# A change to a kernel

A Trainium2 kernel in raw Bass for eight cores. Each change is traced through the code before it is run; then its result is given, and at the end why.

## The inputs

The reference program's inputs, by name, type and shape, before any split over the cores:

~~~text
x: float32 [4, 1024, 512]
ctx_1024: float32 [4, 1024, 512]
L0_attn_Wq: float32 [512, 512]
L0_attn_Wk: float32 [512, 512]
L0_attn_Wv: float32 [512, 512]
L0_attn_Wo: float32 [512, 512]
L0_attn_bo: float32 [512]
L0_xattn_wq: float32 [512, 512]
L0_xattn_wk: float32 [512, 512]
L0_xattn_wv: float32 [512, 512]
L0_xattn_wo: float32 [512, 512]
L0_ffn_kernel: float32 [512, 512]
L0_ffn_bias: float32 [512]
L0_ffn_a: float32 [512, 16]
L0_ffn_b: float32 [16, 512]
~~~

## The kernel

This version passes the check below. Parts that the changes do not touch are left out, as marked.

~~~python
from contextlib import ExitStack
import numpy as np
import concourse.bass as bass
from concourse import mybir
F32 = mybir.dt.float32
F32R = mybir.dt.float32r
BF16 = mybir.dt.bfloat16
ALU = mybir.AluOpType
ACT = mybir.ActivationFunctionType
RED = bass.bass_isa.ReduceOp
AX = mybir.AxisListType.X
P = 128
D = 512
C = D // P
HEADS = 16
HD = D // HEADS
EPS = 1e-5
MASKED = -1.0e30
def mm3(pe, out, lhsT, rhs, first, last):
    (lh, ll), (rh, rl) = lhsT, rhs
    pe.matmul(out, lh, rh, start=first, stop=False)
    pe.matmul(out, lh, rl, start=False, stop=False)
    return pe.matmul(out, ll, rh, start=False, stop=last)
def transposes(pe, bank, src, ident):
    for i, s in enumerate(src):
        last = pe.transpose(bank[:, i * P:(i + 1) * P], s, ident)
    return last
def decoder(nc, x, cxT, Wq, Wk, WvT, Wo, bo, wqT, wkT, wvT, woT, w, bias, aT, b, ident_in, masks_in, out):
    N = x.shape[0]
    OWN = cxT.shape[1]
    T, TQ = N // P, OWN // P
    HALF = OWN // 2
    H = 4
    SCALE_LIN = float(1.0 / np.sqrt(np.float32(HD))) / D
    RANK = aT.shape[0]
    ROUND = 1.5 * 2.0 ** 23
    PAIRS = OWN // P
    R = P // 2
    U = R // 8
    NU = 2 * U
    K = 3 * HD
    FIRST = U + 2
    LAG = 2
    PT = U
    SCALE = float(np.float32(1.0) / np.sqrt(np.float32(HD)))
    qk = nc.dram_tensor("qk", (2, 2, D, OWN), F32, kind="Internal").ap()
    vd = nc.dram_tensor("vd", (OWN, D), F32, kind="Internal").ap()
    nmd = nc.dram_tensor("nmd", (2, 2, HEADS, U, 8), F32, kind="Internal").ap()
# ... lines 49 to 51 left out
    def sb(name, shape, dt=F32, at=ctx):
        used[at] = used.get(at, 0) + int(np.prod(shape[1:])) * (2 if dt is BF16 else 4)
        return at.enter_context(nc.sbuf_tensor(name, shape, dt))
    def pair(name, shape, at=ctx):
        return sb(name + "_hi", shape, F32R, at), sb(name + "_lo", shape, F32R, at)
    def sem(name):
        return nc.alloc_semaphore(name)
    def sems(name, n):
        return [sem(f"{name}{i}") for i in range(n)]
    with ctx:
        ps = ctx.enter_context(nc.psum_tensor("psum", [P, 8, 512], F32))
        xt = sb("xt", [P, TQ, D])
        h = sb("h", [P, H, D])
        eq = sb("eq", [P, 2, D])
        ident, identr, identb = sb("ident", [P, P]), sb("identr", [P, P], F32R), sb("identb", [P, P], BF16)
        bob = sb("bob", [P, D])
        maskf = [sb(f"maskf{i}", [P, HEADS, 8]) for i in range(2)]
        mask = [sb(f"mask{i}", [P, HEADS, 8], BF16) for i in range(2)]
        aTs, bs = sb("aT", [RANK, D]), sb("b", [RANK, D])
        bn, mv, rstd = sb("bn", [P, H, 6]), sb("mv", [P, H, 2]), sb("rstd", [P, H])
        power, spare, ones = sb("power", [P, 1]), sb("spare", [P, 1]), sb("ones", [P, HD])
        nmq, smq, rsq = (sb(n, [P, TQ]) for n in ("nmq", "smq", "rsq"))
        nmk, smk, rsk = (sb(n, [P, C]) for n in ("nmk", "smk", "rsk"))
        top, topall, step, inv = (sb(n, [P, 1]) for n in ("top", "topall", "step", "inv"))
        mx = sb("mx", [P, NU])
        nm = [sb(f"nm{i}", [P, P], F32R) for i in range(2)]
        nmt = [sb(f"nmt{i}", [2 * U, P], F32R) for i in range(2)]
        def over(*users):
            got, size = [], 0
            for user in users[:-1]:
                with ExitStack() as at:
                    got.append(user(at))
                    size = max(size, used[at])
            before = used[ctx]
            got.append(users[-1](ctx))
            if (rest := size - (used[ctx] - before)) > 0:
                sb(f"rest{before}", [P, rest // 4])
            return got
        xo, cT_hi, hT3 = over(
            lambda at: sb("xo", [P, T - TQ, D], F32, at),
            lambda at: sb("cT_hi", [P, C, OWN], F32R, at),
# ... lines 93 to 118 left out
        hT2 = M
        wq, (vt, oT, avs, o) = over(
            lambda at: pair("wq", [P, C, D], at),
            lambda at: ([sb(f"vt{i}", [P, NU, HD], F32, at) for i in range(PAIRS)], pair("oT", [P, C, P], at),
                        sb("avs", [P, C * R], F32, at), sb("o", [P, C, R], F32, at)))
# ... lines 124 to 127 left out
        qs, ks = [qs0, qs1, qs2, qs3], [ks0, ks1] + ks23
        wvl, wff = wq, wk
        wvT_s, wo_s = [a[:, :, :] for a in wk], [a[:, :, :] for a in qT]
        raw0, qg = over(lambda at: sb("raw0", [P, C, D], F32, at), lambda at: sb("qg", [P, NU, P], F32R, at))
        raw1, kg = over(lambda at: sb("raw1", [P, C, D], F32, at), lambda at: sb("kg", [P, NU, P], F32R, at))
        rows = [xt[:, t, :] for t in range(TQ)] + [xo[:, t, :] for t in range(T - TQ)]
        raw_q, raw_k = ek[:, :, 0:D], ek[:, :, D:2 * D]
        av = ps[:, 6, 0:256].rearrange("p (c r) -> p c r", c=C)
        av_s = avs[:, :].rearrange("p (c r) -> p c r", c=C)
        misc = ps[:, 7, :]
        den = misc[:, 0:C * R].rearrange("p (c r) -> p c r", c=C)
        den_last = ps[:, 0, 0:C * R].rearrange("p (c r) -> p c r", c=C)
        ld_id, ld_c, ld_vo, ld_x, ld_w = sem("ld_id"), sem("ld_c"), sems("ld_vo", C), sems("ld_x", T), sems("ld_w", 2)
        ld_ct, ld_xk, ld_xv, ld_xq, ld_xo, ld_f = (sem(n) for n in ("ld_ct", "ld_xk", "ld_xv", "ld_xq", "ld_xo", "ld_f"))
        ld_bb = sem("ld_bb")
        setup, setup_pool = sem("setup"), sem("setup_pool")
        vo_hi, v_lo, o_lo_w = sem("vo_hi"), sem("v_lo"), sem("o_lo_w")
        vo_pe, vow_hi, vow_lo = sem("vo_pe"), sem("vow_hi"), sem("vow_lo")
        w_hi, wq_lo, wq_lo_rest, wk_lo, wk_lo_rest = (
            sem(n) for n in ("w_hi", "wq_lo", "wq_lo_rest", "wk_lo", "wk_lo_rest"))
        ct_hi, ct_lo, ct_lo_rest, xv_lo_rest = sem("ct_hi"), sem("ct_lo"), sem("ct_lo_rest"), sem("xv_lo_rest")
        xk_hi, xk_lo, xv_hi, xv_lo, xq_hi, xq_lo, xo_hi, xo_lo = (
            sem(n) for n in ("xk_hi", "xk_lo", "xv_hi", "xv_lo", "xq_hi", "xq_lo", "xo_hi", "xo_lo"))
        bn_ready, var_eps, var_ready, rstd_ready, h_ready = (sem(n) for n in ("bn", "ve", "var", "rstd", "h_ready"))
        hn_hi, hn_lo, xb_done = sem("hn_hi"), sem("hn_lo"), sem("xb")
        hT_pe, hT_hi, hT_lo = sem("hT_pe"), sem("hT_hi"), sem("hT_lo")
        q_pe, q_max, q_exp = sem("q_pe"), sem("q_max"), sem("q_exp")
        qT_pe, qT_hi, qT_lo = sem("qT_pe"), sem("qT_hi"), sem("qT_lo")
        k_pe, k_max, k_exp = sem("k_pe"), sem("k_max"), sem("k_exp")
        kn_pe, kn_hi, kn_lo = sem("kn_pe"), sem("kn_hi"), sem("kn_lo")
        M_pe, M_hi, M_lo = sem("M_pe"), sem("M_hi"), sem("M_lo")
        rq_ready, rk_ready, c_scale = sem("rq"), sem("rk"), sem("c_scale")
        c_pe, c_hi, c_done = sem("c_pe"), sem("c_hi"), sem("c_done")
        o_pe, x1_done = sem("o_pe"), sem("x1_done")
        kp_pe, kp_hi, kp_lo, st_k = sem("kp_pe"), sem("kp_hi"), sem("kp_lo"), sems("st_k", 2)
        vp_pe, vp_out, st_v = sem("vp_pe"), sem("vp_out"), sems("st_v", TQ)
        qp_pe, qp_hi, qp_lo, st_q = sem("qp_pe"), sem("qp_hi"), sem("qp_lo"), sems("st_q", PAIRS)
        top_ready, all_ready, q_step, lora, ffn_whole, ffn_hi, ffn_lo = (
            sem(n) for n in ("top_r", "all_r", "q_step", "lora", "ffn_whole", "ffn_hi", "ffn_lo"))
        ld_ks, ld_qs, ld_v = sems("ld_ks", PAIRS), sems("ld_qs", PAIRS), sems("ld_v", PAIRS)
        g_pe, g_max = sem("g_pe"), sem("g_max")
        nm_hi, nm_lo, nm_pe, nm_t, nm_st = (sem(n) for n in ("nm_hi", "nm_lo", "nm_pe", "nm_t", "nm_st"))
        nm_ld = sems("nm_ld", 2)
        qg_done, kg_done = sem("qg_done"), sem("kg_done")
        t_pe, t_exp, a_pe = sem("t_pe"), sem("t_exp"), sem("a_pe")
# ... lines 173 to 179 left out
        def probs(k):
            w = R - 8 * (k % U)
            wide = R if w > R // 2 else R // 2
            return pt[k % PT][:, 0:HEADS * wide].rearrange("p (c r) -> p c r", c=HEADS)[:, :, 0:w]
        def parts(w):
            return [slice(0, 8), slice(8, 16)] if w > R // 2 else [slice(0, 16)]
        def banks(n, w):
            flat = ps[:, n:n + (2 if w > R // 2 else 1), :].rearrange("p a n -> p (a n)")
            return flat.rearrange("p (c r) -> p c r", c=HEADS)[:, :, 0:w]
        def scores(k):
            return banks(3 * (k % 2), 8 * (k % U + 1))
        def shifted(k):
            w = R - 8 * (k % U)
            return banks(3 * (k % 2) + (1 if w > R // 2 else 2), w)
        def turn_bank(n):
            return n % 2 if n < T else 2 + n % 2 if n < T + 2 else 4 + n % T if n < T + TQ else 4 if n == T + TQ + PAIRS - 2 else 7
        def qT_bank(t):
            return 5 + 2 * (t % 2)
        VO_ORDER = (1, 3, 0, 2)
        def k_banks(dc):
            n = (4, 6, 2, 4)[dc]
            return ps[:, n:n + 2, :]
        def halves(t):
            return (slice(0, D // 2), slice(D // 2, D)) if t == TQ - 1 else (slice(0, D),)
        def feed_bank(t, i):
            return ps[:, (3, 7, 1, 2)[t] + 3 * i, :]
        def y_bank(p):
            return ps[:, 7 if p < PAIRS - 1 else 3, :]
        def turned(n):
            if n < T:
                return [a[:, :, n * P:(n + 1) * P] for a in hT_v]
            if n < T + TQ:
                return [a[:, :, (n - T) * P:(n - T + 1) * P] for a in hT2]
            return [a[:, :, :] for a in hT3[n % 2]]
        sides = [("key", 0), ("low", 0), ("low", 1), ("low", 2), ("low", 3), ("key", 1), ("key", 2), ("key", 3)]
        def side(kind, i):
            return sides.index((kind, i)) % 2
        def val_bank(t):
            return (6, 7, 2, 5)[t]
        def q_bank(half, two):
            return ps[:, ((4, 5), (7, 6))[half][two], :].rearrange("p (c n) -> p c n", c=2)
        def first_chunks(eng, g, hl, q):
            quad = slice(HD * q, HD * (q + 1))
            eng.dma_start(qs[0][HD * g:HD * (g + 1), :, :].rearrange("d (c q) r -> d c q r", q=4)[:, :, q, :].bitcast(F32),
                          qres[hl][quad, :, 0:P].bitcast(F32)).then_inc(ld_qs[0], 16)
        @block.sync
        def _(sp):
            def load_vo(c):
                sp.dma_start(raw0[:, c, :], WvT[c * P:(c + 1) * P, :]).then_inc(ld_vo[c], 16)
                sp.dma_start(raw1[:, c, :], Wo[c * P:(c + 1) * P, :]).then_inc(ld_vo[c], 16)
            def load_x(t):
                sp.dma_start(rows[t], x[t * P:(t + 1) * P, :]).then_inc(ld_x[t], 16)
            def load_whole(dst, src, done):
                sp.dma_start(dst, src.rearrange("(c p) n -> p c n", p=P)).then_inc(done, 16)
# ... lines 234 to 240 left out
            load_x(2)
            load_whole(raw_q, Wq, ld_w[0])
            for t in range(3, T):
                load_x(t)
            load_whole(raw_k, Wk, ld_w[1])
            sp.dma_start(bob[:, :], bo.partition_broadcast(P)).then_inc(ld_c, 16)
            for i in range(2):
# ... lines 248 to 262 left out
            def store_k(g):
                sp.wait_ge(kp_lo, g + 1)
                for hl in range(2):
                    sp.dma_start(qk[1, hl, g * P:(g + 1) * P, :], kres[g % 2][hl][:, :].bitcast(F32)).then_inc(st_k[g % 2], 16)
            def store_q(p):
                sp.wait_ge(qp_lo, 2 * (p // 2 + 1))
                own = slice(p % 2 * P, (p % 2 + 1) * P)
                for hl in range(2):
                    sp.dma_start(qk[0, hl].rearrange("(c p) r -> p c r", p=P)[:, :, p * P:(p + 1) * P],
                                 qres[hl][:, :, own].bitcast(F32)).then_inc(st_q[p], 16)
            def store_v(t):
                sp.wait_ge(vp_out, t + 1)
                sp.dma_start(vd[t * P:(t + 1) * P, :], vals[:, t % 2, :]).then_inc(st_v[t], 16)
            def load_chunks(i, p):
                dst, done = ((qs, ld_qs), (ks, ld_ks))[i]
                for g in range(3):
                    hl = (0, 0, 1)[g] if i == 0 else (0, 1, 0)[g]
                    sp.dma_start(dst[p][HD * g:HD * (g + 1), :, :].bitcast(F32),
                                 qk[i, hl].rearrange("(c d) r -> d c r", d=HD)[:, :, p * P:(p + 1) * P]
                                 ).then_inc(done[p], 16)
            store_v(0)
            store_v(1)
            sp.wait_ge(xb_done, TQ)
            sp.dma_start(bob[:, :], bias.partition_broadcast(P)).then_inc(ld_bb, 16)
            store_k(0)
            sp.wait_ge(xq_lo, 1)
# ... lines 289 to 308 left out
            def maxima(p, hd):
                sp.wait_ge(nm_t, 2 * p + (hd + 1))
                if p > 0:
                    sp.wait_ge(nm_ld[hd], 16 * p)
                for hl in range(2):
                    sp.dma_start(nmd[hd, hl].rearrange("c u r -> u c r"), nmt[hd][U * hl:U * (hl + 1), :].bitcast(F32)
                                 .rearrange("u (c r) -> u c r", c=HEADS)).then_inc(nm_st, 16)
                sp.wait_ge(nm_st, 64 * p + 32 * (hd + 1))
                sp.dma_start(qs[p][K:K + 2, :, R * hd:R * (hd + 1)].bitcast(F32),
                             nmd[hd].rearrange("l c u r -> l c (u r)")).then_inc(nm_ld[hd], 16)
            def store_y(t):
                for i, cols in enumerate(halves(t)):
                    sp.wait_ge(f_done, t + 1 + i)
                    sp.dma_start(out[t * P:(t + 1) * P, cols], rows[t][:, cols]).then_inc(st_y[t], 16)
            def load_v(p):
                sp.dma_start(vt[p][:, :, :], vf[p * P * HEADS:(p + 1) * P * HEADS, :].rearrange(
                    "(t p) e -> p t e", p=P)).then_inc(ld_v[p], 16)
# ... lines 326 to 339 left out
            maxima(1, 1)
            load_chunks(1, 3)
            load_v(2)
            maxima(2, 0)
            load_v(3)
            for p in range(2, PAIRS):
                maxima(p, 1)
                if p + 1 < PAIRS:
                    maxima(p + 1, 0)
            for t in range(TQ):
                store_y(t)
            for t in range(TQ):
                sp.wait_ge(st_y[t], 16 * len(halves(t)))
        @block.gpsimd
        def _(pool):
            pool.memset(power[:, :], -0.5).then_inc(setup_pool, 1)
            pool.memset(ones[:, :], 1.0).then_inc(setup_pool, 1)
            pool.wait_ge(setup_pool, 2)
            def root(n):
                pool.wait_ge(var_ready, n + 1)
                pool.tensor_tensor(rstd[:, n % H:n % H + 1], mv[:, n % H, 1:2], power[:, :], ALU.pow
                                   ).then_inc(rstd_ready, 1)
            def low_wo(c):
                pool.wait_ge(vo_hi, 2 * c + 2)
                pool.tensor_tensor(wo_s[1][:, c, :], raw1[:, c, :], wo_s[0][:, c, :], ALU.subtract).then_inc(o_lo_w, 1)
            def low_wq(c):
                pool.wait_ge(w_hi, 1)
                pool.tensor_tensor(wq[1][:, c, :], raw_q[:, c, :], wq[0][:, c, :], ALU.subtract).then_inc(wq_lo, 1)
            def low_wk(c):
                pool.wait_ge(w_hi, 2)
                pool.tensor_tensor(wk[1][:, c, :], raw_k[:, c, :], wk[0][:, c, :], ALU.subtract).then_inc(wk_lo, 1)
            def low_rows(t):
                pool.wait_ge(hn_hi, t + 1)
                pool.tensor_tensor(hn[1][:, t, :], h[:, t % H, :], hn[0][:, t, :], ALU.subtract).then_inc(hn_lo, 1)
            def low_whole(dst, src, hi, done):
                pool.wait_ge(hi, 1)
                pool.tensor_tensor(dst[1], src, dst[0], ALU.subtract).then_inc(done, 1)
            low_wo(0)
            root(0)
            low_wo(1)
            root(1)
            low_wo(2)
            low_wo(3)
            root(2)
            low_rows(0)
            low_rows(1)
            root(3)
            low_wq(0)
            low_wq(1)
            root(4)
            low_rows(2)
            root(5)
            for t in range(3, T):
                low_rows(t)
                if t + 3 < T:
                    root(t + 3)
                if t - 3 < 3:
                    low_wk(t - 3)
            low_whole([a[:, 0:2, :] for a in cT], raw0[:, 0:2, :], ct_hi, ct_lo)
            low_whole([a[:, 0:2, :] for a in wvl], raw0[:, 0:2, :], xv_hi, xv_lo)
            pool.wait_ge(ld_c, 80)
            pool.wait_ge(h_ready, TQ)
            for t in range(TQ):
                pool.tensor_tensor(rows[t], rows[t], bob[:, :], ALU.add).then_inc(xb_done, 1)
            low_whole([a[:, :, :] for a in wk], raw1[:, :, :], xk_hi, xk_lo)
            pool.wait_ge(top_ready, 1)
            pool.partition_all_reduce(topall[:, :], top[:, :], P, RED.max).then_inc(all_ready, 1)
            low_whole(xq, raw1[:, :, :], xq_hi, xq_lo)
            root(T)
            root(T + 1)
# ... lines 410 to 431 left out
            def last_bias(t):
                pool.wait_ge(h_ready, T + TQ + t + 1)
                pool.tensor_tensor(rows[t], rows[t], bob[:, :], ALU.add).then_inc(xb2_done, 1)
            pool.wait_ge(ld_bb, 16)
            for p in range(PAIRS):
                for k in range(NU):
                    if p < PAIRS - 1:
                        unit(p, k)
                    if p > 0 and k == U + 2:
                        root(T + TQ + p - 1)
                    if p > 0 and k == U + 4:
                        last_bias(p - 1)
            root(T + TQ + TQ - 1)
            last_bias(TQ - 1)
        @block.vector
        def _(v):
            def stats(n, src):
                v.bn_stats(bn[:, n % H, :], src).then_inc(bn_ready, 1)
                v.wait_ge(bn_ready, n + 1)
                v.memset(spare[:, :], 0.0)
                v.bn_aggr(mv[:, n % H, :], bn[:, n % H, :]).then_inc(var_eps, 1)
                v.wait_ge(var_eps, n + 1)
                v.tensor_scalar(mv[:, n % H, 1:2], mv[:, n % H, 1:2], EPS, None, ALU.add).then_inc(var_ready, 1)
            def layernorm(n, src):
                if H <= n < T + H:
                    v.wait_ge(hn_lo, n - H + 1)
                v.wait_ge(rstd_ready, n + 1)
                v.tensor_scalar(h[:, n % H, :], src, mv[:, n % H, 0:1], rstd[:, n % H:n % H + 1],
                                ALU.subtract, ALU.mult).then_inc(h_ready, 1)
            def first_stats(t):
                v.wait_ge(ld_x[t], 16)
                stats(t, rows[t])
            def first_norm(t):
                layernorm(t, rows[t])
            def turn_low(n):
                v.wait_ge(hT_hi, n + 1)
                bank = ps[:, turn_bank(n), :].rearrange("p (c n) -> p c n", c=C)
                v.tensor_tensor(turned(n)[1], bank, turned(n)[0], ALU.subtract).then_inc(hT_lo, 1)
            def low_wv(c):
                v.wait_ge(vo_hi, 2 * c + 1)
                v.tensor_tensor(wvT_s[1][:, c, :], raw0[:, c, :], wvT_s[0][:, c, :], ALU.subtract).then_inc(v_lo, 1)
            low_wv(0)
            first_stats(0)
            low_wv(1)
            first_norm(0)
            first_stats(1)
            low_wv(2)
            low_wv(3)
            first_norm(1)
            first_stats(2)
            turn_low(0)
            first_norm(2)
            first_stats(3)
            v.wait_ge(w_hi, 1)
            v.tensor_tensor(wq[1][:, 2:C, :], raw_q[:, 2:C, :], wq[0][:, 2:C, :], ALU.subtract).then_inc(wq_lo_rest, 1)
            first_norm(3)
            turn_low(1)
            first_stats(4)
            turn_low(2)
            first_norm(4)
            first_stats(5)
            def q_max_of(t):
                v.wait_ge(q_pe, t + 1)
                v.tensor_reduce(nmq[:, t:t + 1], ps[:, 2 + t % 2, :], AX, ALU.max, negate=True).then_inc(q_max, 1)
            def qT_low(t):
                v.wait_ge(qT_hi, t + 1)
                bank = ps[:, qT_bank(t), :].rearrange("p (c n) -> p c n", c=C)
                v.tensor_tensor(qT[1][:, :, t * P:(t + 1) * P], bank, qT[0][:, :, t * P:(t + 1) * P],
                                ALU.subtract).then_inc(qT_lo, 1)
            for i in range(3, T):
                turn_low(i)
                if i + 2 < T:
                    first_norm(i + 2)
                if i + 3 < T:
                    first_stats(i + 3)
                if i - 3 < TQ:
                    q_max_of(i - 3)
                if i in (3, 4):
                    for f in ((1, 3), (0, 2))[i - 3]:
                        v.wait_ge(vow_hi, VO_ORDER.index(f) + 1)
                        v.tensor_tensor(wvo[1][:, f, :], ps[:, 4 + f, :], wvo[0][:, f, :], ALU.subtract).then_inc(vow_lo, 1)
                if i == 5:
                    v.wait_ge(w_hi, 2)
                    v.tensor_tensor(wk[1][:, 3:C, :], raw_k[:, 3:C, :], wk[0][:, 3:C, :], ALU.subtract).then_inc(wk_lo_rest, 1)
                if 0 <= i - 5:
                    qT_low(i - 5)
            def low_rest(dst, hi, done):
                v.wait_ge(hi, 1)
                v.tensor_tensor(dst[1][:, 2:C, :], raw0[:, 2:C, :], dst[0][:, 2:C, :], ALU.subtract).then_inc(done, 1)
            def k_max_of(dc):
                v.wait_ge(k_pe, dc + 1)
                v.tensor_reduce(nmk[:, dc:dc + 1], k_banks(dc), mybir.AxisListType.XY, ALU.max,
                                negate=True).then_inc(k_max, 1)
# ... lines 525 to 534 left out
            for hd in range(2):
                v.tensor_scalar(nm[hd][:, :], ident[:, :], 0.0, None, ALU.mult).then_inc(setup, 1)
            k_max_of(2)
            low_rest(wvl, xv_hi, xv_lo_rest)
            k_max_of(3)
            flat = raw0[:, :, :].rearrange("p c n -> p (c n)")
            def link(ins, n):
                ins.then_inc(q_step, 1)
                v.wait_ge(q_step, n)
            def quantize(i):
                if i == 0:
                    v.wait_ge(all_ready, 1)
                    link(v.tensor_scalar(step[:, :], topall[:, :], float(np.float32(1.0) / np.float32(7.0)), None,
                                         ALU.mult), 1)
                    link(v.reciprocal(inv[:, :], step[:, :]), 2)
                elif i == 1:
                    link(v.tensor_scalar(flat, flat, inv[:, :], ROUND, ALU.mult, ALU.add), 3)
                elif i == 2:
                    link(v.tensor_scalar(flat, flat, ROUND, 7.0, ALU.subtract, ALU.min), 4)
                else:
                    link(v.tensor_scalar(flat, flat, -8.0, None, ALU.max), 5)
            for t in range(T):
                v.wait_ge(kn_hi, t + 1)
                v.tensor_tensor(k_v[1][:, t, :], ps[:, t % 2, :], k_v[0][:, t, :], ALU.subtract).then_inc(kn_lo, 1)
                if t == 0:
# ... lines 560 to 563 left out
                    v.wait_ge(rk_ready, 1)
                    v.tensor_scalar(rsk[:, :], rsk[:, :], SCALE_LIN, None, ALU.mult).then_inc(c_scale, 1)
                if t == 3:
                    v.wait_ge(ld_f, 16)
# ... lines 568 to 573 left out
            def k_low(g):
                v.wait_ge(kp_hi, g + 1)
                v.tensor_tensor(kres[g % 2][1][:, :], ps[:, side("key", g), :], kres[g % 2][0][:, :], ALU.subtract
                                ).then_inc(kp_lo, 1)
            def dequantize(c):
                v.wait_ge(lora, c + 1)
                v.scalar_tensor_tensor(out=raw0[:, c, :], in0=raw0[:, c, :], scalar=step[:, 0:1],
                                       in1=ps[:, side("low", c), :], op0=ALU.mult, op1=ALU.add).then_inc(ffn_whole, 1)
            k_low(0)
            v.wait_ge(c_scale, 1)
            for dc in range(C):
                dequantize(dc)
                v.wait_ge(c_hi, dc + 1)
                v.scalar_tensor_tensor(out=c_v[1][:, dc, :], in0=ps[:, 6 + dc % 2, :], scalar=rsk[:, dc:dc + 1],
                                       in1=c_v[0][:, dc, :], op0=ALU.mult, op1=ALU.subtract).then_inc(c_done, 1)
            k_low(1)
            def first_residual(t):
                v.wait_ge(o_pe, t + 1)
                v.scalar_tensor_tensor(out=rows[t], in0=ps[:, 6 + t % 2, :], scalar=rsq[:, t:t + 1], in1=rows[t],
                                       op0=ALU.mult, op1=ALU.add).then_inc(x1_done, 1)
            def own_stats(t):
                v.wait_ge(x1_done, t + 1)
                stats(T + t, rows[t])
            def own_norm(t):
                layernorm(T + t, rows[t])
            def q_low(half, two):
                v.wait_ge(qp_hi, 2 * half + two + 1)
                own = slice(2 * two, 2 * two + 2)
                v.tensor_tensor(qres[1][:, own, :], q_bank(half, two), qres[0][:, own, :], ALU.subtract
                                ).then_inc(qp_lo, 1)
# ... lines 604 to 610 left out
            own_norm(1)
            turn_low(T)
            k_low(2)
            turn_low(T + 1)
            k_low(3)
            for two in range(2):
# ... lines 617 to 623 left out
            def first_pass(p, k):
                v.wait_ge(g_pe, p * NU + (k + 1))
                v.tensor_reduce(mx[:, k:k + 1], scores(k), mybir.AxisListType.XY, ALU.max,
                                negate=True).then_inc(g_max, 1)
            def negate(p, hd):
                v.wait_ge(g_max, p * NU + U * (hd + 1))
                if p > 0:
                    v.wait_ge(nm_pe, 2 * p + (hd - 1))
                m = mx[:, U * hd:U * (hd + 1)]
                v.tensor_copy(nm[hd][:, 0:U], m).then_inc(nm_hi, 1)
                v.wait_ge(nm_hi, 2 * p + (hd + 1))
                v.tensor_tensor(nm[hd][:, U:2 * U], m, nm[hd][:, 0:U], ALU.subtract).then_inc(nm_lo, 1)
            def invert(p, hd, half):
                v.wait_ge(den_pe, 2 * p + (hd + 1))
                own = slice(C // 2 * half, C // 2 * (half + 1))
                v.reciprocal(o[:, own, :], den[:, own, :]).then_inc(rec_done, 1)
            def normalize(p, hd):
                v.wait_ge(o_out, 2 * p + (hd + 1))
                v.wait_ge(rec_done, 2 * (2 * p + (hd + 1)))
                v.tensor_tensor(o[:, :, :], av_s, o[:, :, :], ALU.mult).then_inc(on_done, 1)
            def normalize_last():
                n = 2 * PAIRS
# ... lines 646 to 648 left out
                for c in range(C + 2):
# ... lines 650 to 653 left out
                    if 1 <= c <= C:
                        v.wait_ge(rec_done, 2 * (n - 1) + c)
                        v.tensor_tensor(o[:, c - 1, :], av_s[:, c - 1, :], o[:, c - 1, :], ALU.mult).then_inc(on_done, 1)
                    if c >= 2:
                        v.wait_ge(oh_hi, n + c - 2)
                        v.tensor_tensor(oT[1][:, c - 2, own], o[:, c - 2, :], oT[0][:, c - 2, own], ALU.subtract
                                        ).then_inc(oh_lo, 1)
            def first_sum(p, hd):
                k = U * hd
                v.wait_ge(t_exp, p * NU + k + 2)
                v.wait_ge(den_pe, 2 * p + (hd - 1))
                v.wait_ge(s_two, 2 * p + hd)
                v.tensor_tensor(total[hd][:, :, 8:R], probs(k)[:, :, 8:R], probs(k + 1), ALU.add).then_inc(s_two, 1)
            def more_sum(i):
                at = 8 * i
                v.wait_ge(t_exp, (PAIRS - 1) * NU + i + 1)
                if i > 2:
                    v.wait_ge(s_add_last, i - 2)
                else:
                    v.wait_ge(s_two, 2 * PAIRS - 1)
                out_ = total[0][:, :, at:R]
                v.tensor_tensor(out_, out_, probs(i), ALU.add).then_inc(s_add_last, 1)
            def low(p, hd):
                v.wait_ge(oh_hi, 2 * p + (hd + 1))
                own = slice(R * hd, R * (hd + 1))
                v.tensor_tensor(oT[1][:, :, own], o[:, :, :], oT[0][:, :, own], ALU.subtract).then_inc(oh_lo, 1)
            def output(p):
                v.wait_ge(y_pe, p + 1)
                v.tensor_tensor(rows[p], y_bank(p), rows[p], ALU.add).then_inc(y_done, 1)
            def last_stats(t):
                v.wait_ge(y_done, t + 1)
                stats(T + TQ + t, rows[t])
            def last_norm(t):
                layernorm(T + TQ + t, rows[t])
            def last_residual(t):
                v.wait_ge(xb2_done, t + 1)
                for i, cols in enumerate(halves(t)):
                    v.wait_ge(f_pe, t + 1 + i)
                    v.tensor_tensor(rows[t][:, cols], feed_bank(t, i)[:, cols], rows[t][:, cols], ALU.add).then_inc(f_done, 1)
            def turn(p, more):
                for slot in range(FIRST, FIRST + NU):
# ... lines 695 to 707 left out
                    if slot == NU + 3 and more == 0:
                        normalize_last()
                        last_residual(1)
                        turn_low(T + TQ + PAIRS - 2)
                    elif slot in (U + 3, NU + 3):
                        invert(p, slot // U - 1, 0)
# ... lines 714 to 718 left out
                    if p > 0:
# ... lines 720 to 723 left out
                        if slot == NU and more > 0:
                            turn_low(T + TQ + p - 1)
                        if slot == NU + 5 and more == 1:
                            last_residual(0)
            for k in range(NU):
                first_pass(0, k)
                if k in (1, 2):
                    turn_low(T + 1 + k)
                if k == U:
                    negate(0, 0)
# ... lines 734 to 743 left out
            last_stats(TQ - 1)
            last_norm(TQ - 1)
            turn_low(T + TQ + TQ - 1)
            last_residual(2)
            last_residual(TQ - 1)
        @block.scalar
        def _(act):
            def high_vo(c):
                act.wait_ge(ld_vo[c], 32)
                act.activation(wvT_s[0][:, c, :], raw0[:, c, :], ACT.Copy).then_inc(vo_hi, 1)
                act.activation(wo_s[0][:, c, :], raw1[:, c, :], ACT.Copy).then_inc(vo_hi, 1)
            def high_whole(dst, src, loaded, done):
                act.wait_ge(loaded, 16)
                act.activation(dst[0], src, ACT.Copy).then_inc(done, 1)
            def turn_high(n):
                act.wait_ge(hT_pe, n + 1)
                if n >= T + TQ + 2:
                    act.wait_ge(f_pe, n - (T + TQ) - 1)
                bank = ps[:, turn_bank(n), :].rearrange("p (c n) -> p c n", c=C)
                act.activation(turned(n)[0], bank, ACT.Copy).then_inc(hT_hi, 1)
            def rows_high(t):
                act.wait_ge(h_ready, t + 1)
                act.activation(hn[0][:, t, :], h[:, t % H, :], ACT.Copy).then_inc(hn_hi, 1)
            high_vo(0)
            high_vo(1)
            rows_high(0)
            high_vo(2)
            high_vo(3)
            turn_high(0)
            rows_high(1)
            high_whole([wq[0][:, :, :]], raw_q, ld_w[0], w_hi)
            turn_high(1)
            rows_high(2)
            turn_high(2)
            def q_exp_of(t):
                act.wait_ge(q_max, t + 1)
                if t >= 2:
                    act.wait_ge(qT_pe, t - 1)
                act.activation(eq[:, t % 2, :], ps[:, 2 + t % 2, :], ACT.Exp, bias=nmq[:, t:t + 1],
                               accum_out=smq[:, t:t + 1]).then_inc(q_exp, 1)
            def qT_high(t):
                act.wait_ge(qT_pe, t + 1)
                bank = ps[:, qT_bank(t), :].rearrange("p (c n) -> p c n", c=C)
                act.activation(qT[0][:, :, t * P:(t + 1) * P], bank, ACT.Copy).then_inc(qT_hi, 1)
            for i in range(3, T):
                turn_high(i)
                rows_high(i)
                if i == 3:
                    act.wait_ge(vo_pe, C)
                    for f in VO_ORDER:
                        act.activation(wvo[0][:, f, :], ps[:, 4 + f, :], ACT.Copy).then_inc(vow_hi, 1)
                    high_whole([wk[0][:, :, :]], raw_k, ld_w[1], w_hi)
                if i >= 4:
                    q_exp_of(i - 4)
                    qT_high(i - 4)
            def k_exp_of(dc):
                act.wait_ge(k_max, dc + 1)
                if dc == 0:
                    act.wait_ge(wk_lo, 3)
                    act.wait_ge(wk_lo_rest, 1)
                act.activation(ek[:, dc, :].rearrange("p (a n) -> p a n", a=2), k_banks(dc), ACT.Exp,
                               bias=nmk[:, dc:dc + 1], accum_out=smk[:, dc:dc + 1]).then_inc(k_exp, 1)
            act.wait_ge(h_ready, T)
            high_whole([cT[0][:, :, :]], raw0[:, :, :], ld_ct, ct_hi)
            k_exp_of(0)
            act.wait_ge(q_pe, TQ)
            high_whole([wvl[0][:, :, :]], raw0[:, :, :], ld_xv, xv_hi)
            k_exp_of(1)
            k_exp_of(2)
            k_exp_of(3)
            for t in range(T):
                act.wait_ge(kn_pe, t + 1)
                act.activation(k_v[0][:, t, :], ps[:, t % 2, :], ACT.Copy).then_inc(kn_hi, 1)
                if t == 1:
                    act.wait_ge(k_pe, C)
                    high_whole([wk[0][:, :, :]], raw1[:, :, :], ld_xk, xk_hi)
            for f in range(C):
                act.wait_ge(M_pe, f + 1)
                act.activation(M[0][:, f, :], ps[:, 2 + f, :], ACT.Copy).then_inc(M_hi, 1)
            def k_high(g):
                act.wait_ge(kp_pe, g + 1)
                if g >= 2:
                    act.wait_ge(st_k[g % 2], 32)
                act.activation(kres[g % 2][0][:, :], ps[:, side("key", g), :], ACT.Copy).then_inc(kp_hi, 1)
            def q_high(half, two):
                act.wait_ge(qp_pe, 2 * half + two + 1)
                if half == 1 and two == 0:
                    act.wait_ge(ld_qs[0], 16 * 12)
                    act.wait_ge(st_q[1], 32)
                act.activation(qres[0][:, 2 * two:2 * two + 2, :], q_bank(half, two), ACT.Copy).then_inc(qp_hi, 1)
            def v_copy(t):
                act.wait_ge(vp_pe, t + 1)
                if t >= 2:
                    act.wait_ge(st_v[t - 2], 16)
                act.activation(vals[:, t % 2, :], ps[:, val_bank(t), :], ACT.Copy).then_inc(vp_out, 1)
            v_copy(0)
            v_copy(1)
            high_whole([xq[0]], raw1[:, :, :], ld_xq, xq_hi)
            k_high(0)
            act.wait_ge(c_scale, 1)
            for dc in range(C):
                act.wait_ge(c_pe, dc + 1)
                act.activation(c_v[0][:, dc, :], ps[:, 6 + dc % 2, :], ACT.Copy, scale=rsk[:, dc:dc + 1]
                               ).then_inc(c_hi, 1)
            for g in range(1, 3):
                k_high(g)
            turn_high(T)
            turn_high(T + 1)
            k_high(3)
            act.wait_ge(ffn_whole, C)
# ... lines 854 to 859 left out
            def unit(p, k):
                n = p * NU + k
                act.wait_ge(t_pe, n + 1)
                if n >= PT:
# ... lines 864 to 868 left out
                    else:
                        act.wait_ge(s_add_last, k % U - 1)
                act.activation(probs(k), shifted(k), ACT.Exp, scale=SCALE).then_inc(t_exp, 1)
                if k % U == 1 and n // U < 2 * PAIRS - 1:
                    first_rows(p, k // U)
            def first_rows(p, hd):
                act.wait_ge(t_exp, p * NU + (U * hd + 1))
                if p > 0:
                    act.wait_ge(den_pe, 2 * p + (hd - 1))
                act.activation(total[hd][:, :, 0:8], probs(U * hd)[:, :, 0:8], ACT.Copy).then_inc(s_first, 1)
            def maxima(p, hd):
                act.wait_ge(nm_pe, 2 * p + (hd + 1))
                if p > 0:
                    act.wait_ge(nm_st, 64 * p + 32 * (hd - 1))
                act.activation(nmt[hd][:, :], misc[0:2 * U, 0:P], ACT.Copy).then_inc(nm_t, 1)
            def gather(p, hd, loaded, done, before, dst, src, order):
                act.wait_ge(loaded[p], 16 * 12 if p == 0 and loaded is ld_qs else 48)
                if p > 0:
                    act.wait_ge(before, p * NU - NU + U * (hd + 1))
                out_ = dst[0:K, U * hd:U * (hd + 1), :].rearrange(order, c=HEADS)
                in_ = src[p][0:K, :, R * hd:R * (hd + 1)].rearrange("p c (u r) -> p u c r", u=U)
                act.activation(out_, in_.bitcast(F32), ACT.Copy).then_inc(done, 1)
            def gather_q(p, hd):
                gather(p, hd, ld_qs, qg_done, g_pe, qg, qs, "p u (c r) -> p u c r")
            def gather_k(p, hd):
                gather(p, hd, ld_ks, kg_done, t_pe, kg, ks, "p u (r c) -> p u c r")
            def high(p, hd):
                own = slice(R * hd, R * (hd + 1))
                if 2 * p + hd < 2 * PAIRS - 1:
                    act.wait_ge(on_done, 2 * p + (hd + 1))
                    act.activation(oT[0][:, :, own], o[:, :, :], ACT.Copy).then_inc(oh_hi, 1)
                else:
                    for c in range(C):
                        act.wait_ge(on_done, 2 * p + (hd + 1) + c)
                        act.activation(oT[0][:, c, own], o[:, c, :], ACT.Copy).then_inc(oh_hi, 1)
            def values_out(p, hd):
                act.wait_ge(a_pe, p * NU + U * (hd + 1))
                if 2 * p + hd > 0:
                    act.wait_ge(on_done, 2 * p + hd)
                act.activation(avs[:, :], av.rearrange("p c r -> p (c r)"), ACT.Copy).then_inc(o_out, 1)
            def turn(p, more):
                for slot in range(FIRST, FIRST + NU):
# ... lines 911 to 914 left out
                    if slot == NU and 0 < p < PAIRS - 1:
                        turn_high(T + TQ + p - 1)
                    if slot == NU + 1 and more >= 1:
                        maxima(p + 1, 1)
# ... lines 919 to 922 left out
                    if slot == NU + 4 and more == 0:
                        turn_high(T + TQ + PAIRS - 2)
                    if slot in (U + 5, NU + 5) and more >= 2:
                        gather_q(p + 2, slot // U - 1)
# ... lines 927 to 930 left out
            v_copy(2)
            turn_high(T + 2)
            turn_high(T + 3)
            gather_q(0, 1)
            act.wait_ge(o_pe, TQ)
            high_whole([wxo[0][:, :, :]], raw1[:, :, :], ld_xo, xo_hi)
            v_copy(3)
            q_high(1, 0)
# ... lines 939 to 957 left out
            for p in range(PAIRS):
                turn(p, min(2, PAIRS - 1 - p))
            turn_high(T + TQ + TQ - 1)
        @block.tensor
        def _(pe):
# ... lines 963 to 975 left out
            def turn_rows(n):
                pe.wait_ge(h_ready, n + 1)
                if 2 <= n < T + TQ:
                    pe.wait_ge(hT_lo, n - 1)
                transposes(pe, ps[:, turn_bank(n), :], [h[:, n % H, c * P:(c + 1) * P] for c in range(C)],
                           ident[:, :]).then_inc(hT_pe, 1)
            def q_product(t):
                pe.wait_ge(hT_lo, t + 1)
                if t >= 2:
                    pe.wait_ge(q_exp, t - 1)
                for c in range(C):
# ... lines 987 to 991 left out
                    last = mm3(pe, ps[:, 2 + t % 2, :], [a[:, c, t * P:(t + 1) * P] for a in hT_v],
                               [a[:, c, :] for a in wq], c == 0, c == C - 1)
                last.then_inc(q_pe, 1)
            def q_transposes(t):
                pe.wait_ge(q_exp, t + 1)
                if t == 0:
                    pe.wait_ge(vow_lo, 2)
                if t >= 2:
                    pe.wait_ge(qT_lo, t - 1)
                transposes(pe, ps[:, qT_bank(t), :], [eq[:, t % 2, c * P:(c + 1) * P] for c in range(C)],
                           ident[:, :]).then_inc(qT_pe, 1)
# ... lines 1003 to 1031 left out
            def vals_of(t, chunks=range(C)):
                if t == 0:
                    for done in (ct_lo, ct_lo_rest, xv_lo, xv_lo_rest):
                        pe.wait_ge(done, 1)
                    pe.wait_ge(k_exp, 2)
                if t == 3:
                    pe.wait_ge(qp_lo, 2)
                for c in chunks:
                    last = mm3(pe, ps[:, val_bank(t), :], [a[:, c, t * P:(t + 1) * P] for a in cT],
                               [a[:, c, :] for a in wvl], c == 0, c == C - 1)
                if C - 1 in chunks:
                    last.then_inc(vp_pe, 1)
# ... lines 1044 to 1060 left out
            for i in range(T + 1):
# ... lines 1062 to 1068 left out
                if i >= 1:
                    t = i - 1
                    if t == 0:
                        pe.wait_ge(q_exp, TQ)
                        pe.wait_ge(hn_lo, T)
                    pe.wait_ge(kn_lo, t + 1)
                    for f in range(C):
# ... lines 1076 to 1079 left out
            def side_free(kind, i):
                at = sides.index((kind, i))
                if at >= 2:
                    kind, i = sides[at - 2]
                    pe.wait_ge(kp_lo if kind == "key" else ffn_whole, i + 1)
            def keys(g):
                side_free("key", g)
                if g == 0:
                    pe.wait_ge(xk_lo, 1)
                    pe.wait_ge(ct_lo, 1)
                for c in range(C):
                    last = mm3(pe, ps[:, side("key", g), :], [a[:, c, g * P:(g + 1) * P] for a in wk],
                               [a[:, c, :] for a in cT], c == 0, c == C - 1)
                last.then_inc(kp_pe, 1)
            def low_rank(c):
                side_free("low", c)
                if c == 0:
                    pe.wait_ge(ld_c, 80)
                pe.matmul(ps[:, side("low", c), :], aTs[:, c * P:(c + 1) * P], bs[:, :], start=True, stop=True).then_inc(lora, 1)
# ... lines 1099 to 1111 left out
            def context(dc):
                if dc < 2:
                    pe.wait_ge(vp_out, dc + 1)
                if dc >= 2:
                    pe.wait_ge(c_done, dc - 1)
                for f in range(C):
                    if dc == 0:
                        pe.wait_ge(M_lo, f + 1)
                    last = mm3(pe, ps[:, 6 + dc % 2, :], [a[:, f, dc * P:(dc + 1) * P] for a in M],
                               [a[:, f, :] for a in wvo], f == 0, f == C - 1)
                last.then_inc(c_pe, 1)
            def mixed(t):
                if t == 0:
                    pe.wait_ge(c_done, C - 1)
                if t >= 2:
                    pe.wait_ge(x1_done, t - 1)
                for dc in range(C):
                    if t == 0:
                        pe.wait_ge(c_done, dc + 1)
                    last = mm3(pe, ps[:, 6 + t % 2, :], [a[:, dc, t * P:(t + 1) * P] for a in qT],
                               [a[:, dc, :] for a in c_v], dc == 0, dc == C - 1)
                last.then_inc(o_pe, 1)
# ... lines 1134 to 1169 left out
            def first_mask(k):
                w_, out_ = 8 * (k % U + 1), scores(k)
                for cs in parts(w_):
                    last = pe.matmul(out_[:, cs, w_ - 8:w_], identb[:, :], mask[0][:, cs, :], start=False, stop=True)
                last.then_inc(g_pe, 1)
# ... lines 1175 to 1192 left out
            def second_mask(k):
                out_ = shifted(k)
                for cs in parts(R - 8 * (k % U)):
                    last = pe.matmul(out_[:, cs, 0:8], identb[:, :], mask[1][:, cs, :], start=False, stop=True)
                last.then_inc(t_pe, 1)
            def value_units(slot):
                return (slot - LAG - 1, slot - LAG) if slot % 2 == 1 and slot > LAG else ()
# ... lines 1200 to 1248 left out
            def output(p, c):
                if p == PAIRS - 1:
                    pe.wait_ge(oh_lo, 2 * p + 2 + c)
                elif c == 0:
                    pe.wait_ge(oh_lo, 2 * p + 2)
                last = mm3(pe, y_bank(p), [t[:, c, :] for t in oT], [t[:, c, :] for t in wxo], c == 0, c == C - 1)
                if c == C - 1:
                    last.then_inc(y_pe, 1)
            def feed(t):
                pe.wait_ge(hT_lo, T + TQ + t + 1)
                if t == 0:
                    pe.wait_ge(ffn_lo, 1)
                    pe.wait_ge(g_max, PAIRS * NU)
                if t == 1:
                    pe.wait_ge(on_done, 2 * PAIRS - 1)
                for i, cols in enumerate(halves(t)):
                    for c in range(C):
                        last = mm3(pe, feed_bank(t, i)[:, cols], [a[:, c, :] for a in hT3[(T + TQ + t) % 2]],
                                   [a[:, c, cols] for a in wff], c == 0, c == C - 1)
                    last.then_inc(f_pe, 1)
# ... lines 1269 to 1296 left out
            QUERIES = (4, 5, 6, 7, 9, 10, 11, 12)
# ... lines 1298 to 1325 left out
def masks():
    c, r = np.divmod(np.arange(P), 8)
    own = np.arange(HEADS)[:, None] + HEADS * np.arange(8)[None, :]
    keys_after = np.where(own[None] <= (HEADS * r + c)[:, None, None], 0.0, MASKED)
    queries_before = np.where(np.arange(P)[:, None, None] <= own[None], 0.0, MASKED)
    return np.stack([keys_after, queries_before]).astype(np.float32)
_INS = ['x', 'ctx_1024', 'L0_attn_Wq', 'L0_attn_Wk', 'L0_attn_Wv', 'L0_attn_Wo', 'L0_attn_bo', 'L0_xattn_wq',
        'L0_xattn_wk', 'L0_xattn_wv', 'L0_xattn_wo', 'L0_ffn_kernel', 'L0_ffn_bias', 'L0_ffn_a', 'L0_ffn_b']
_TRANSPOSED = ('L0_attn_Wv', 'L0_xattn_wq', 'L0_xattn_wk', 'L0_xattn_wv', 'L0_xattn_wo', 'L0_ffn_a')
CORES = 8
def kernel(**inputs):
# ... lines 1337 to 1340 left out
    def add(name, a):
        arrays[f"in_{name}_dram"] = a
        args.append(nc.dram_tensor(f"in_{name}_dram", a.shape, mybir.dt.from_np(a.dtype), kind="ExternalInput").ap())
    B, N, _ = np.shape(inputs["x"])
    OWN = B * N // CORES
# ... lines 1346 to 1353 left out
        add(name, np.ascontiguousarray(a.T if name in _TRANSPOSED else a))
    add("ident", np.eye(P, dtype=np.float32))
    add("masks", masks())
    args.append(nc.dram_tensor("out_0_dram", (OWN, D), F32, kind="ExternalOutput").ap())
# ... lines 1358 to 1362 left out
~~~

## The check

Each version is built for the chip and then run in the instruction-level simulator with its race detector on. The run must end, and the outputs must be finite and agree with the reference within bounds. A version can fail by a data race, a semaphore race, a deadlock, NaN or inf, wrong values, a read of memory that it has not written, or a refusal by the build. The simulator fills memory that was never written with NaN and refuses most reads of bytes that still belong to an earlier tile. The race detector takes semaphore waits and drains, with what follows from them, as order. Queue order serves between TensorE's matmuls and transposes, except in the row-tile case below; on another engine it does not order a compute instruction's write after an earlier compute instruction's read, whatever the distance. It also counts as data races, when nothing orders them, two engines on one PSUM bank and 32-partition quadrant, reads included; two matmuls from different row tiles of one tiling mode into one bank and quadrant; and two Pool instructions in which different Q7 cores both read or both write the same 16 partitions, the cores being counted from each operand's start partition. A wait on an engine's compute instruction covers its earlier compute instructions. Most reads of SBUF or PSUM bytes last written under another tensor's name are refused, padding included.

## Change 1, to the kernel above

~~~diff
--- before.py
+++ after.py
@@ -69,6 +69,7 @@
         mask = [sb(f"mask{i}", [P, HEADS, 8], BF16) for i in range(2)]
         aTs, bs = sb("aT", [RANK, D]), sb("b", [RANK, D])
         bn, mv, rstd = sb("bn", [P, H, 6]), sb("mv", [P, H, 2]), sb("rstd", [P, H])
+        shift = sb("shift", [P, H])
         power, spare, ones = sb("power", [P, 1]), sb("spare", [P, 1]), sb("ones", [P, HD])
         nmq, smq, rsq = (sb(n, [P, TQ]) for n in ("nmq", "smq", "rsq"))
         nmk, smk, rsk = (sb(n, [P, C]) for n in ("nmk", "smk", "rsk"))
@@ -149,6 +150,7 @@
         xk_hi, xk_lo, xv_hi, xv_lo, xq_hi, xq_lo, xo_hi, xo_lo = (
             sem(n) for n in ("xk_hi", "xk_lo", "xv_hi", "xv_lo", "xq_hi", "xq_lo", "xo_hi", "xo_lo"))
         bn_ready, var_eps, var_ready, rstd_ready, h_ready = (sem(n) for n in ("bn", "ve", "var", "rstd", "h_ready"))
+        shift_ready = sem("shift_ready")
         hn_hi, hn_lo, xb_done = sem("hn_hi"), sem("hn_lo"), sem("xb")
         hT_pe, hT_hi, hT_lo = sem("hT_pe"), sem("hT_hi"), sem("hT_lo")
         q_pe, q_max, q_exp = sem("q_pe"), sem("q_max"), sem("q_exp")
@@ -357,6 +359,8 @@
             pool.wait_ge(setup_pool, 2)
             def root(n):
                 pool.wait_ge(var_ready, n + 1)
+                if H <= n < T + H:
+                    pool.wait_ge(h_ready, n - H + 1)
                 pool.tensor_tensor(rstd[:, n % H:n % H + 1], mv[:, n % H, 1:2], power[:, :], ALU.pow
                                    ).then_inc(rstd_ready, 1)
             def low_wo(c):
@@ -453,7 +457,7 @@
                 v.wait_ge(var_eps, n + 1)
                 v.tensor_scalar(mv[:, n % H, 1:2], mv[:, n % H, 1:2], EPS, None, ALU.add).then_inc(var_ready, 1)
             def layernorm(n, src):
-                if H <= n < T + H:
+                if n < T + H:
                     v.wait_ge(hn_lo, n - H + 1)
                 v.wait_ge(rstd_ready, n + 1)
                 v.tensor_scalar(h[:, n % H, :], src, mv[:, n % H, 0:1], rstd[:, n % H:n % H + 1],
@@ -461,8 +465,12 @@
             def first_stats(t):
                 v.wait_ge(ld_x[t], 16)
                 stats(t, rows[t])
-            def first_norm(t):
-                layernorm(t, rows[t])
+            def first_shift(t):
+                v.wait_ge(rstd_ready, t + 1)
+                if t >= H:
+                    v.wait_ge(h_ready, t - H + 1)
+                v.tensor_scalar(shift[:, t % H:t % H + 1], mv[:, t % H, 0:1], rstd[:, t % H:t % H + 1], -1.0,
+                                ALU.mult, ALU.mult).then_inc(shift_ready, 1)
             def turn_low(n):
                 v.wait_ge(hT_hi, n + 1)
                 bank = ps[:, turn_bank(n), :].rearrange("p (c n) -> p c n", c=C)
@@ -472,23 +480,23 @@
                 v.tensor_tensor(wvT_s[1][:, c, :], raw0[:, c, :], wvT_s[0][:, c, :], ALU.subtract).then_inc(v_lo, 1)
             low_wv(0)
             first_stats(0)
+            first_shift(0)
             low_wv(1)
-            first_norm(0)
             first_stats(1)
+            first_shift(1)
             low_wv(2)
             low_wv(3)
-            first_norm(1)
             first_stats(2)
             turn_low(0)
-            first_norm(2)
+            first_shift(2)
             first_stats(3)
+            first_shift(3)
+            turn_low(1)
             v.wait_ge(w_hi, 1)
             v.tensor_tensor(wq[1][:, 2:C, :], raw_q[:, 2:C, :], wq[0][:, 2:C, :], ALU.subtract).then_inc(wq_lo_rest, 1)
-            first_norm(3)
-            turn_low(1)
             first_stats(4)
+            first_shift(4)
             turn_low(2)
-            first_norm(4)
             first_stats(5)
             def q_max_of(t):
                 v.wait_ge(q_pe, t + 1)
@@ -501,7 +509,7 @@
             for i in range(3, T):
                 turn_low(i)
                 if i + 2 < T:
-                    first_norm(i + 2)
+                    first_shift(i + 2)
                 if i + 3 < T:
                     first_stats(i + 3)
                 if i - 3 < TQ:
@@ -761,20 +769,31 @@
                     act.wait_ge(f_pe, n - (T + TQ) - 1)
                 bank = ps[:, turn_bank(n), :].rearrange("p (c n) -> p c n", c=C)
                 act.activation(turned(n)[0], bank, ACT.Copy).then_inc(hT_hi, 1)
+            def first_norm(t):
+                act.wait_ge(shift_ready, t + 1)
+                if t >= H:
+                    act.wait_ge(hn_lo, t - H + 1)
+                    act.wait_ge(hT_pe, t - H + 1)
+                act.activation(h[:, t % H, :], rows[t], ACT.Identity, bias=shift[:, t % H:t % H + 1],
+                               scale=rstd[:, t % H:t % H + 1]).then_inc(h_ready, 1)
             def rows_high(t):
                 act.wait_ge(h_ready, t + 1)
                 act.activation(hn[0][:, t, :], h[:, t % H, :], ACT.Copy).then_inc(hn_hi, 1)
             high_vo(0)
             high_vo(1)
+            first_norm(0)
+            high_vo(2)
+            first_norm(1)
+            turn_high(0)
+            high_vo(3)
             rows_high(0)
-            high_vo(2)
-            high_vo(3)
-            turn_high(0)
+            first_norm(2)
+            turn_high(1)
+            high_whole([wq[0][:, :, :]], raw_q, ld_w[0], w_hi)
+            first_norm(3)
             rows_high(1)
-            high_whole([wq[0][:, :, :]], raw_q, ld_w[0], w_hi)
-            turn_high(1)
+            turn_high(2)
             rows_high(2)
-            turn_high(2)
             def q_exp_of(t):
                 act.wait_ge(q_max, t + 1)
                 if t >= 2:
@@ -786,6 +805,8 @@
                 bank = ps[:, qT_bank(t), :].rearrange("p (c n) -> p c n", c=C)
                 act.activation(qT[0][:, :, t * P:(t + 1) * P], bank, ACT.Copy).then_inc(qT_hi, 1)
             for i in range(3, T):
+                if i + 1 < T:
+                    first_norm(i + 1)
                 turn_high(i)
                 rows_high(i)
                 if i == 3:
~~~

### Trace

1. The hunks, in the diff's order.
 - SBUF: a new tensor `shift`, [P, 4] fp32, 16 bytes per partition.
 - Semaphore: a new `shift_ready`.
 - Pool `root(n)`: for 4 <= n < T+4 an added wait `h_ready >= n-3`, before the write of `rstd` slot n%4.
 - Vector `layernorm`: the guard `H <= n < T + H` becomes `n < T + H`.
 - Vector: `first_norm` is replaced by `first_shift(t)`, which reads `mv`, `rstd` and writes `shift` slot t%4.
 - Vector call order: shifts take the place of norms, and `turn_low(1)` moves before the `wq_lo_rest` work.
 - Vector loop: `first_norm(i + 2)` becomes `first_shift(i + 2)`.
 - Scalar: a new `first_norm(t)` reads `rows[t]`, `shift`, `rstd`, and writes `h` slot t%4 with `h_ready`. The opening calls are reordered.
 - Scalar loop: `first_norm(i + 1)` goes ahead of `turn_high(i)`.

2. Operands and space. `shift` is written by a `tensor_scalar` with a [P,1] pointer scalar and an immediate -1.0, giving -mean*rstd. The activation computes func(scale*in + bias), with scale and bias as per-partition pointers, as the Trainium skill states in its page "ScalarE: Activation LUTs". With `Identity` that is x*rstd - mean*rstd, the same normalisation up to rounding. Everything lies in SBUF from partition 0. The new tensor is 16 bytes per partition; no space sum was made.

3. Who writes `shift`, `rstd` and `rows[t]` before the first scalar read? `first_norm(0)` waits `shift_ready >= 1`. Vector increments that after `v.wait_ge(rstd_ready, 1)` and, earlier, `v.wait_ge(ld_x[0], 16)`. The DMA, the pow and the shift are therefore all ordered before the read. Middle trip t=4: `shift_ready >= 5` gives the same chain. Last trip t=T-1 is of the same form. The reads are covered.

4. Is reuse of `shift` and `rstd` safe? For t=4, `first_shift` waits `h_ready >= 1`, so `first_norm(0)` has finished reading slot 0. `root(4)` waits `h_ready >= 1` before overwriting `rstd` slot 0; its `var_ready >= 5` comes from `stats(4)`, issued after `first_shift(0)` on Vector. `root(T+3)` waits `h_ready >= T`. From T+4 on, the `rstd` readers of the previous round are Vector layernorms, which precede the `var_ready` increment. Both slots are guarded.

5. Is `mv` safe on Vector's own queue, where a write after an earlier read needs a wait? `stats(4)` does `bn_stats`, then `v.wait_ge(bn_ready, 5)`, before `bn_aggr` writes `mv` slot 0. That wait is on an instruction issued after `first_shift(0)`, so it covers its read. `stats(6)` in the loop at i=3 comes after `first_shift(2)` likewise. No race here.

6. `h` slots. Scalar `first_norm(4)` overwrites slot 0 after `hn_lo >= 1` (Pool's read, which itself follows `rows_high(0)`'s read through `hn_hi`) and `hT_pe >= 1` (the PE transposes' read). All readers are covered. The edited `layernorm` guard is called only with n >= T, since `own_norm` and `last_norm` use T+t and T+TQ+t, so dropping the lower bound alters nothing there.

7. `h_ready` now has two incrementing engines. Scalar makes 1..T; Vector starts at T+1 in `own_norm(0)`, behind `x1_done`, which rests on `o_pe` and, through the context products, on `hn_lo >= T`. The scalar increments precede it, so no wait can be met by a wrong increment.

8. Does the new scalar order make progress? The calls are now: `high_vo(0)`, `high_vo(1)`, `first_norm(0)`, `high_vo(2)`, `first_norm(1)`, `turn_high(0)`, `high_vo(3)`, `rows_high(0)`, `first_norm(2)`, `turn_high(1)`, `high_whole(wq)`, `first_norm(3)`, `rows_high(1)`, `turn_high(2)`, `rows_high(2)`.
 - `first_norm(0)` needs `shift_ready` 1: `low_wv(0)` (`vo_hi` 1), `root(0)` after `low_wo(0)` (`vo_hi` 2). After `high_vo(1)`, `vo_hi` is 4. It proceeds.
 - `first_norm(1)` needs `low_wv(1)` (`vo_hi` 3) and `root(1)` after `low_wo(1)` (`vo_hi` 4). It proceeds.
 - `turn_high(0)` needs `hT_pe` 1. `turn_rows(0)` needs `h_ready` 1, which is there. Whether a product needing `high_vo(3)` stands ahead of it on the PE lies in the left-out lines, and nothing is assumed about it.

9. Continuing, on the supposition that the PE supplies that transpose.
 - `high_vo(3)` brings `vo_hi` to 8, and `rows_high(0)` brings `hn_hi` to 1.
 - `first_norm(2)` needs `shift_ready` 3. Vector passes `low_wv(2)` (5), `low_wv(3)` (7), `stats(2)`, `turn_low(0)` (`hT_hi` 1), then waits `rstd_ready` 3. Pool passes `low_wo(2)` (6), `low_wo(3)` (8), `root(2)`. It proceeds, with `h_ready` 3.
 - `turn_high(1)` needs `turn_rows(1)`, and `high_whole` needs `ld_w[0]`.

10. Next, `first_norm(3)`: `act.wait_ge(shift_ready, 4)`. Who gives the fourth increment? Vector's `first_shift(3)`, which first does `v.wait_ge(rstd_ready, 4)`. That increment is Pool's `root(3)`. Pool's unchanged order is `root(2)`, `low_rows(0)`, `low_rows(1)`, `root(3)`. `low_rows(0)` waits `hn_hi >= 1`, which holds. `low_rows(1)` does `pool.wait_ge(hn_hi, t + 1)`, that is `hn_hi >= 2`. The only increment of `hn_hi` is in `rows_high`, and the second is `rows_high(1)`, which stands directly after `first_norm(3)` on Scalar. `hn_hi` stays at 1.

11. Can another line break the ring? Engine waits block their own queue, and the skill's PSUM page calls the ScalarE, VectorE and GpSimdE queues strict FIFO. Pool cannot reach `root(3)` past `low_rows(1)`, and Scalar cannot reach `rows_high(1)` past `first_norm(3)`. In the old code norms were on Vector, and Scalar reached `rows_high(1)` with only `h_ready` 2 needed, so no ring existed. The ring is Scalar (`shift_ready` 4) -> Vector (`rstd_ready` 4) -> Pool (`hn_hi` 2) -> Scalar.

12. Weighing. The ring of step 10 is closed by printed lines alone and is met on every schedule, during the first four rows. If the hidden PE order stalled `turn_high(0)` instead, that would be a hang as well. The new buffers and reused slots showed no race, and the arithmetic is sound. The forecast is a deadlock, with `shift_ready` at 3, `rstd_ready` at 3 and `hn_hi` at 1.

Verdict before the run: it deadlocks (chance of passing: 2 in 100).

### Result

The version deadlocked.

~~~text
DeadlockException: Deadlock detected!
simulate(): machine quiescent with 20 timeline(s) still parked — deadlock:
  core 0 I-1114: parked on SemWait { wait: SyncWait { sync_type: semaphore, id: 153, ant_name: Some("shift_ready"), wait_mode: sem_ge_imm, wait_value: Some(4), wait_reg: None }, receive_overhead_ns: 8 }
  core 0 I-1752: parked on SemWait { wait: SyncWait { sync_type: semaphore, id: 152, ant_name: Some("h_ready"), wait_mode: sem_ge_imm, wait_value: Some(4), wait_reg: None }, receive_overhead_ns: 12 }
  core 0 I-249: parked on SemWait { wait: SyncWait { sync_type: semaphore, id: 154, ant_name: Some("hn_hi"), wait_mode: sem_ge_imm, wait_value: Some(2), wait_reg: None }, receive_overhead_ns: 35 }
  core 0 I-508: parked on SemWait { wait: SyncWait { sync_type: semaphore, id: 151, ant_name: Some("rstd"), wait_mode: sem_ge_imm, wait_value: Some(4), wait_reg: None }, receive_overhead_ns: 7 }
[cut]
~~~

## Trying a fix

Step 10 found it: the parked waits are Scalar's `shift_ready` 4 in `first_norm(3)`, Vector's `rstd` 4 and Pool's `hn_hi` 2; `h_ready` 4 is the PE's `turn_rows(3)`. The repair issues `rows_high(1)` first, since it needs only `h_ready` 2. The message is cut.

~~~diff
--- before.py
+++ after.py
@@ -791,6 +791,6 @@
             turn_high(1)
             high_whole([wq[0][:, :, :]], raw_q, ld_w[0], w_hi)
+            rows_high(1)
             first_norm(3)
-            rows_high(1)
             turn_high(2)
             rows_high(2)
~~~

`rows_high(1)` lifts `hn_hi` to 2, so Pool reaches `root(3)`, then Vector `first_shift(3)` and Scalar `first_norm(3)`. In the loop, each `root` needed follows only `low_rows` whose high half is already issued. No storage or count changes. The risk is the left-out PE order: `first_norm(5)` now follows the wait for `vo_pe`, and `first_norm(6)` follows `qT_high(0)`, so a turn placed earlier could hang. A pass seems more likely. Chance of passing: 73 in 100.

The patched version passed the check.

The pass confirms that the ring was the fault and that the left-out TensorE order tolerates the later `first_norm` calls; the patched version was not run on a chip. The patch cures it and gives up only the start of `first_norm(3)` ahead of `rows_high(1)`. Moving Pool's `low_rows(1)` behind `root(3)` would open the ring too. "`h_ready` 4 is the PE's `turn_rows(3)`" rests on left-out call lines and is only likely.

## Why change 1 failed

The rule comes from the code and the message: a wait blocks all later work of its own engine. In the passing kernel the same Pool order was harmless, because `rows_high(1)` had nothing ahead of it on Scalar that needed a row 3 statistic.

A chip would be harmed too: the skill's hang page names an unsatisfiable set of semaphore waits as a cause of hangs (not run).

The trace in hindsight. The forecast was right, by the real cause. Step 10 decided it, and the counts in step 12 fit the parked waits.

One false phrase, in step 11: the old Scalar could reach `rows_high(1)` "with only `h_ready` 2 needed". The old order also put `turn_high(0)` ahead of it, which needs `hT_pe` 1. The ring is still absent there.

Step 8 left the hidden TensorE order open and step 9 supposed that it supplies the transposes; the result settles that `turn_high(0)` and `turn_high(1)` were passed. Step 7's order for `h_ready` and the reuse checks of steps 4 to 6 fit the patched version's pass in the simulator. No second fault showed.

To carry over. When a step of a row pipeline moves to another engine, look at the in-order queue it now stands in, and check that no producer it waits for, directly or through other engines, is queued behind a wait whose increment comes after the moved step in that queue.
